# Selective state-space scan followed by an int8-quantized linear layer with residual

A Trainium2 kernel in raw Bass, and a series of changes to it. Each change is traced through the code, then its result is given.

The kernel walks 32 chunks of 512 tokens, and `schedule` splits each chunk into 64 slots, with work for the next chunk (`pre`) and the previous one (`post`) placed between the slots of the current one. In `pre`, a chunk is normalized, projected, and turned into a softplus step size in `DEL`. In `main`, the scalar engine forms decay factors in `A`, the tensor engine transposes `DB` into PSUM, and the vector engine scans each of 16 states and accumulates into `X`. In `post`, the result is normalized again, rounded to integers with a magic constant, multiplied by the quantized weight in `wqb`, rescaled, and added to `X` with a bias before the store. Five engine queues run in parallel, and counted semaphores order them; buffers rotate by chunk or state index.

## The inputs

The reference program's inputs, by name, type and shape:

~~~text
L0_attn_x: float32 [8, 2048, 512]
L0_attn_A_log: float32 [512, 16]
L0_attn_D: float32 [512]
L0_attn_x_proj_w: float32 [96, 512]
L0_attn_dt_proj_w: float32 [512, 64]
L0_attn_dt_proj_b: float32 [512]
L0_ffn_weight_q: int8 [512, 512]
L0_ffn_weight_scale: float32 [512]
L0_ffn_bias: float32 [512]
~~~

## The kernel

This version passes the check below.

~~~python
import concourse.bass as bass
from concourse import mybir
from contextlib import ExitStack
def build(nc, x, a_log, d_skip, wxp, wdt, dt_b, wq, ws, bias, out):
    fp32 = mybir.dt.float32
    bf16 = mybir.dt.bfloat16
    int32 = mybir.dt.int32
    int64 = mybir.dt.int64
    ALU = mybir.AluOpType
    ACT = mybir.ActivationFunctionType
    AX = mybir.AxisListType
    B, LB, D, NS = 8, 2048, 512, 16
    L = 512
    T = L // 128
    KB = D // 128
    NCH = B * LB // L
    CPB = LB // L
    NSL = NS * 4
    MAGIC = 12582912.0
    NX = 4
    xf = x.rearrange("b l d -> (b l) d")
    of = out.rearrange("b l d -> (b l) d")
    ctx = ExitStack()
    with ctx:
        def sb(name, shape, dt=fp32):
            return ctx.enter_context(nc.sbuf_tensor(name, shape, dt))
        def ps(name, shape, dt=fp32):
            return ctx.enter_context(nc.psum_tensor(name, shape, dt))
        def sem(name):
            return ctx.enter_context(nc.semaphore(name))
        X = [sb(f"X{i}", [128, T, D]) for i in range(NX)]
        XN = [sb(f"XN{i}", [128, T, D]) for i in range(2)]
        DEL = [sb(f"DEL{i}", [128, KB, L]) for i in range(2)]
        XT = sb("XT", [128, KB, L])
        XP = sb("XP", [96, L])
        BC = [sb(f"BC{i}", [128, T, 32]) for i in range(2)]
        Z = sb("Z", [128, KB, L])
        E = sb("E", [128, KB, L])
        TMP = sb("TMP", [128, 2, D])
        A = [sb(f"A{i}", [128, KB, L]) for i in range(3)]
        DB = [sb(f"DB{i}", [128, T, D]) for i in range(3)]
        CAR = sb("CAR", [128, NS, KB])
        C = sb("C", [128, T, D])
        Q = sb("Q", [128, T, D], bf16)
        QT = sb("QT", [128, T, KB, 128], bf16)
        O = sb("O", [128, 2, D])
        ST = [sb(f"ST{i}", [128, T, 6]) for i in range(2)]
        MV = [sb(f"MV{i}", [128, T, 2]) for i in range(2)]
        SM = [sb(f"SM{i}", [128, 8, T]) for i in range(2)]
        AM = sb("AM", [128, 4, T])
        ones = sb("ones", [128, 128])
        eps = sb("eps", [128, 1])
        idf = sb("idf", [128, 128])
        idb = sb("idb", [128, 128], bf16)
        wqb = sb("wqb", [128, KB, D], bf16)
        wxs = sb("wxs", [128, KB, 96])
        wds = sb("wds", [64, D])
        dbs = sb("dbs", [128, KB])
        al = sb("al", [128, KB, NS])
        ae = sb("ae", [128, KB, NS])
        an = sb("an", [128, KB, NS])
        dsk = sb("dsk", [128, D])
        wsb = sb("wsb", [128, D])
        bib = sb("bib", [128, D])
        PB = [ps(f"PB{i}", [128, L]) for i in range(2)]
        PH = [ps(f"PH{i}", [128, D]) for i in range(2)]
        PM = [ps(f"PM{i}", [128, 512]) for i in range(2)]
        PQ = [ps(f"PQ{i}", [128, 512]) for i in range(2)]
        s_w = sem("s_w")
        s_w2 = sem("s_w2")
        s_xl = [sem(f"s_xl{i}") for i in range(NX)]
        s_out = [sem(f"s_out{i}") for i in range(NX)]
        s_cst = sem("s_cst")
        s_id = sem("s_id")
        s_one = sem("s_one")
        s_ae = sem("s_ae")
        s_an = sem("s_an")
        s_wb = sem("s_wb")
        s_db = sem("s_db")
        s_car = sem("s_car")
        s_exp = sem("s_exp")
        s_tb = sem("s_tb")
        s_th = sem("s_th")
        s_scan = sem("s_scan")
        s_acc = sem("s_acc")
        s_bn = [sem(f"s_bn{i}") for i in range(2)]
        s_ag = [sem(f"s_ag{i}") for i in range(2)]
        s_rs = [sem(f"s_rs{i}") for i in range(2)]
        s_lv = [sem(f"s_lv{i}") for i in range(2)]
        s_nw = [sem(f"s_nw{i}") for i in range(2)]
        s_xn = sem("s_xn")
        s_dm = sem("s_dm")
        s_ax = sem("s_ax")
        s_xt = sem("s_xt")
        s_xe = sem("s_xe")
        s_xp = sem("s_xp")
        s_xpe = sem("s_xpe")
        s_bct = sem("s_bct")
        s_bce = sem("s_bce")
        s_dt = sem("s_dt")
        s_z = sem("s_z")
        s_zc = sem("s_zc")
        s_e = sem("s_e")
        s_ln = sem("s_ln")
        s_del = sem("s_del")
        s_dlt = sem("s_dlt")
        s_du = sem("s_du")
        s_c = sem("s_c")
        s_am = sem("s_am")
        s_k = sem("s_k")
        s_t = sem("s_t")
        s_cl = sem("s_cl")
        s_q = sem("s_q")
        s_qt = sem("s_qt")
        s_qe = sem("s_qe")
        s_mm = sem("s_mm")
        s_o = sem("s_o")
        s_yb = sem("s_yb")
        s_fin = sem("s_fin")
        block = ctx.enter_context(nc.Block())
        def schedule(main, pre, post, first, last):
            for k in range(-1, NCH + 1):
                for slot in range(NSL):
                    if 0 <= k < NCH:
                        main(k, slot)
                    elif k == NCH and slot < 4 and last:
                        last(slot)
                    if k + 1 < NCH:
                        for f in pre.get(slot, ()):
                            f(k + 1)
                    if k - 1 >= 0:
                        for f in post.get(slot, ()):
                            f(k - 1)
        def at(table, slot, f, *args):
            table.setdefault(slot, []).append(lambda p: f(p, *args))
        def car_done(s):
            n = 0
            full, k = divmod(s, NS)
            n = (full - full // CPB) * NS
            if full % CPB != CPB - 1:
                n += k + 1
            return n
        @block.sync
        def _(sp):
            def load(k):
                i = k % NX
                if k >= NX:
                    sp.wait_ge(s_out[i], 16 * (k // NX))
                sp.dma_start(X[i][:, :, :], xf[k * L:(k + 1) * L, :].rearrange("(t p) d -> p t d", p=128))\
                  .then_inc(s_xl[i], 16)
            load(0)
            sp.dma_start(wxs[:, :, :], wxp.rearrange("(k p) e -> p k e", p=128)).then_inc(s_w, 16)
            sp.dma_start(wds[:, :], wdt).then_inc(s_w, 16)
            sp.dma_start(dbs[:, :], dt_b).then_inc(s_w, 16)
            sp.dma_start(al[:, :, :], a_log.rearrange("(k p) n -> p k n", p=128)).then_inc(s_w, 16)
            sp.dma_start(dsk[:, :], d_skip.partition_broadcast(128)).then_inc(s_w, 16)
            load(1)
            for h, stage in enumerate((C, E)):
                sp.dma_start(stage[:, :, :].rearrange("p t d -> p (t d)").bitcast(int64).rearrange("p (k o) -> p k o", k=2),
                             wq[256 * h:256 * h + 256, :].rearrange("(k p) o -> p k o", p=128)).then_inc(s_w2, 16)
            sp.dma_start(wsb[:, :], ws.partition_broadcast(128)).then_inc(s_w2, 16)
            sp.dma_start(bib[:, :], bias.partition_broadcast(128)).then_inc(s_w2, 16)
            load(2)
            load(3)
            for k in range(NCH):
                sp.wait_ge(s_fin, T * (k + 1))
                sp.dma_start(of[k * L:(k + 1) * L, :].rearrange("(t p) d -> p t d", p=128), X[k % NX][:, :, :])\
                  .then_inc(s_out[k % NX], 16)
                if k + NX < NCH:
                    load(k + NX)
            for i in range(NX):
                sp.wait_ge(s_out[i], 16 * ((NCH - 1 - i) // NX + 1))
        @block.gpsimd
        def _(gp):
            gp.memset(ones[:, :], 1.0).then_inc(s_one, 1)
            gp.memset(eps[:, :], 1e-5).then_inc(s_one, 1)
            gp.wait_ge(s_one, 2)
            gp.affine_select(out=idf[:, :], in_=ones[:, :], compare_op=ALU.is_equal, fill=0.0,
                             base=0, pattern=[[-1, 128]], channel_multiplier=1).then_inc(s_id, 1)
            gp.wait_ge(s_id, 1)
            gp.tensor_copy(idb[:, :], idf[:, :]).then_inc(s_id, 1)
            gp.wait_ge(s_ae, 1)
            gp.tensor_scalar(an[:, :, :], ae[:, :, :], -1.0, 1.0, ALU.mult, ALU.mult).then_inc(s_an, 1)
            def state(s):
                k, n = divmod(s, NS)
                if n == 0:
                    gp.wait_ge(s_du, T * (k + 1))
                    gp.wait_ge(s_bce, k + 1)
                if s >= 3:
                    gp.wait_ge(s_tb, 4 * (s - 3) + 4)
                for j in range(T):
                    i = gp.tensor_scalar(DB[s % 3][:, j, :], XN[k % 2][:, j, :], BC[k % 2][:, j, n:n + 1], 1.0,
                                         ALU.mult, ALU.mult)
                i.then_inc(s_db, 1)
            def carry(s):
                k, n = divmod(s, NS)
                if k % CPB != CPB - 1:
                    gp.wait_ge(s_scan, 4 * (s + 1))
                    gp.tensor_copy(CAR[:, n, :], A[s % 3][:, :, L - 1]).then_inc(s_car, 1)
            def main(k, slot):
                if slot % 4:
                    return
                s = NS * k + slot // 4
                if s == 0:
                    state(0)
                if s + 1 < NS * NCH and (s + 1) % NS:
                    state(s + 1)
                if s >= 1:
                    carry(s - 1)
            def newton(p, w):
                m, sm, c0 = MV[w], SM[w], 5 * p
                gp.wait_ge(s_rs[w], p + 1)
                gp.tensor_tensor(sm[:, 2, :], sm[:, 0, :], sm[:, 0, :], ALU.mult).then_inc(s_nw[w], 1)
                gp.tensor_scalar(sm[:, 1, :], m[:, :, 1], 1e-5, 1.0, ALU.add, ALU.mult).then_inc(s_nw[w], 1)
                gp.wait_ge(s_nw[w], c0 + 2)
                gp.tensor_tensor(sm[:, 3, :], sm[:, 2, :], sm[:, 1, :], ALU.mult).then_inc(s_nw[w], 1)
                gp.wait_ge(s_nw[w], c0 + 3)
                gp.tensor_scalar(sm[:, 4, :], sm[:, 3, :], -0.5, 1.5, ALU.mult, ALU.add).then_inc(s_nw[w], 1)
                gp.tensor_scalar(sm[:, 6, :], m[:, :, 0], -1.0, 1.0, ALU.mult, ALU.mult)
                gp.wait_ge(s_nw[w], c0 + 4)
                gp.tensor_tensor(sm[:, 5, :], sm[:, 0, :], sm[:, 4, :], ALU.mult).then_inc(s_nw[w], 1)
            def xn(p, j):
                if j == 0:
                    gp.wait_ge(s_nw[0], 5 * p + 5)
                    if p >= 2:
                        gp.wait_ge(s_db, NS * (p - 1))
                gp.tensor_scalar(XN[p % 2][:, j, :], X[p % NX][:, j, :], SM[0][:, 6, j:j + 1],
                                 SM[0][:, 5, j:j + 1], ALU.add, ALU.mult).then_inc(s_xn, 1)
            def skip(p, j):
                gp.wait_ge(s_xn, T * p + j + 1)
                n = T * p + j
                if n >= 2:
                    gp.wait_ge(s_ax, n - 1)
                if n == 0:
                    gp.wait_ge(s_w, 80)
                gp.tensor_tensor(TMP[:, j % 2, :], XN[p % 2][:, j, :], dsk[:, :], ALU.mult).then_inc(s_dm, 1)
                gp.wait_ge(s_dm, n + 1)
                gp.tensor_tensor(X[p % NX][:, j, :], X[p % NX][:, j, :], TMP[:, j % 2, :], ALU.add).then_inc(s_ax, 1)
            def magic(p, j):
                n = T * p + j
                gp.wait_ge(s_k, 4 * p + 4)
                gp.tensor_scalar(C[:, j, :], C[:, j, :], AM[:, 3, j:j + 1], MAGIC, ALU.mult, ALU.add).then_inc(s_t, 1)
            def addbias(p, j):
                n = T * p + j
                if n == 0:
                    gp.wait_ge(s_w2, 64)
                gp.wait_ge(s_c, n + 1)
                gp.tensor_tensor(X[p % NX][:, j, :], X[p % NX][:, j, :], bib[:, :], ALU.add).then_inc(s_yb, 1)
            def final(p, j):
                n = T * p + j
                gp.wait_ge(s_o, n + 1)
                gp.wait_ge(s_yb, n + 1)
                gp.tensor_tensor(X[p % NX][:, j, :], X[p % NX][:, j, :], O[:, j % 2, :], ALU.add).then_inc(s_fin, 1)
            pre, post = {}, {}
            at(pre, 7, newton, 0)
            for j in range(T):
                at(pre, 8 + j, xn, j)
                at(pre, 13 + 3 * j, skip, j)
                at(post, 27 + 2 * j, magic, j)
                at(post, 36 + 2 * j, addbias, j)
                at(post, 50 + 3 * j, final, j)
            at(post, 11, newton, 1)
            at(pre, 63, lambda p: state(NS * p) if p > 0 else None)
            def last(slot):
                if slot == 0:
                    carry(NS * NCH - 1)
            schedule(main, pre, post, None, last)
        @block.scalar
        def _(act):
            act.preload_act_table_set("natural_log_exp_and_others")
            act.wait_ge(s_w, 80)
            act.activation(ae[:, :, :], al[:, :, :], ACT.Exp).then_inc(s_ae, 1)
            def main(k, slot):
                s = NS * k + slot // 4
                n, g = s % NS, slot % 4
                if n == 0:
                    act.wait_ge(s_del, KB * k + g + 1)
                    if k == 0:
                        act.wait_ge(s_an, 1)
                if g == 0 and s >= 3:
                    act.wait_ge(s_th, 4 * (s - 2))
                    act.wait_ge(s_car, car_done(s - 3))
                act.activation(A[s % 3][:, g, :], DEL[k % 2][:, g, :], ACT.Exp, scale=an[:, g, n:n + 1])\
                   .then_inc(s_exp, 1)
            def root(p, w):
                act.wait_ge(s_ag[w], T * (p + 1))
                if p >= 1:
                    act.wait_ge(s_nw[w], 5 * p)
                if p == 0 and w == 0:
                    act.wait_ge(s_one, 2)
                act.activation(SM[w][:, 7, :], MV[w][:, :, 1], ACT.Ln, bias=eps[:, 0:1]).then_inc(s_lv[w], 1)
                act.wait_ge(s_lv[w], p + 1)
                act.activation(SM[w][:, 0, :], SM[w][:, 7, :], ACT.Exp, scale=-0.5).then_inc(s_rs[w], 1)
            def xt_out(p, g):
                n = KB * p + g
                act.wait_ge(s_xt, n + 1)
                if g == 0 and p >= 1:
                    act.wait_ge(s_xp, p)
                act.activation(XT[:, g, :], PM[g % 2][:, :], ACT.Copy).then_inc(s_xe, 1)
            def xp_out(p):
                act.wait_ge(s_xp, p + 1)
                if p >= 1:
                    act.wait_ge(s_dt, KB * p)
                act.activation(XP[:, :], PM[0][0:96, :], ACT.Copy).then_inc(s_xpe, 1)
            def bc_out(p):
                act.wait_ge(s_bct, p + 1)
                if p >= 2:
                    act.wait_ge(s_db, NS * (p - 1))
                    act.wait_ge(s_acc, 4 * NS * (p - 1))
                act.activation(BC[p % 2][:, :, :], PM[1][:, :].rearrange("p (t e) -> p t e", t=T)[:, :, 64:96],
                               ACT.Copy).then_inc(s_bce, 1)
            def z_out(p, g):
                n = KB * p + g
                act.wait_ge(s_dt, n + 1)
                if g == 0 and p >= 1:
                    act.wait_ge(s_del, KB * p)
                act.activation(Z[:, g, :], PM[g % 2][:, :], ACT.Identity, bias=dbs[:, g:g + 1]).then_inc(s_z, 1)
            def sp_exp(p, g):
                n = KB * p + g
                act.wait_ge(s_zc, n + 1)
                act.activation(E[:, g, :], E[:, g, :], ACT.Exp).then_inc(s_e, 1)
            def sp_ln(p, g):
                n = KB * p + g
                act.wait_ge(s_e, n + 1)
                act.activation(E[:, g, :], E[:, g, :], ACT.Ln, bias=1.0).then_inc(s_ln, 1)
            def centre(p, j):
                n = T * p + j
                if j == 0:
                    act.wait_ge(s_nw[1], 5 * p + 5)
                    act.wait_ge(s_wb, 2)
                    if p >= 1:
                        act.wait_ge(s_q, T * p)
                act.activation(C[:, j, :], X[p % NX][:, j, :], ACT.Identity, bias=SM[1][:, 6, j:j + 1]).then_inc(s_c, 1)
            def quant(p, j):
                n = T * p + j
                act.wait_ge(s_cl, n + 1)
                if j == 0 and p >= 1:
                    act.wait_ge(s_qt, T * p)
                act.activation(Q[:, j, :], C[:, j, :], ACT.Copy, bias=-MAGIC).then_inc(s_q, 1)
            def qt_out(p, j):
                n = T * p + j
                act.wait_ge(s_qt, n + 1)
                if j == 0 and p >= 1:
                    act.wait_ge(s_mm, T * p)
                act.activation(QT[:, j, :, :].rearrange("p k l -> p (k l)"),
                               PQ[j % 2][:, :].bitcast(bf16)[:, 0:512], ACT.Copy).then_inc(s_qe, 1)
            pre, post = {}, {}
            at(pre, 5, root, 0)
            at(post, 9, root, 1)
            for g in range(KB):
                at(pre, 14 + 2 * g, xt_out, g)
                at(pre, 33 + 2 * g, z_out, g)
                at(pre, 37 + 2 * g, sp_exp, g)
                at(pre, 39 + 2 * g, sp_ln, g)
            at(pre, 27, xp_out)
            at(pre, 30, bc_out)
            for j in range(T):
                at(post, 14 + j, centre, j)
                at(post, 31 + 2 * j, quant, j)
                at(post, 34 + 2 * j, qt_out, j)
            schedule(main, pre, post, None, None)
        @block.tensor
        def _(pe):
            pe.wait_ge(s_id, 2)
            def tb(s, g):
                if g == 0:
                    pe.wait_ge(s_db, s + 1)
                n = 4 * s + g
                if n >= 2:
                    pe.wait_ge(s_scan, n - 1)
                for j in range(T):
                    i = pe.transpose(PB[n % 2][:, j * 128:(j + 1) * 128], DB[s % 3][:, j, g * 128:(g + 1) * 128],
                                     idf[:, :])
                i.then_inc(s_tb, 1)
            def th(s, j):
                if j == 0:
                    pe.wait_ge(s_scan, 4 * s + 4)
                n = 4 * s + j
                if n >= 2:
                    pe.wait_ge(s_acc, n - 1)
                for g in range(KB):
                    i = pe.transpose(PH[n % 2][:, g * 128:(g + 1) * 128], A[s % 3][:, g, j * 128:(j + 1) * 128],
                                     idf[:, :])
                i.then_inc(s_th, 1)
            def main(k, slot):
                s, g = NS * k + slot // 4, slot % 4
                tb(s, g)
                if s >= 1:
                    th(s - 1, g)
            def last(slot):
                th(NS * NCH - 1, slot)
            def x_t(p, g):
                if g == 0:
                    pe.wait_ge(s_xn, T * (p + 1))
                    if p >= 1:
                        pe.wait_ge(s_du, T * p)
                elif g >= 2:
                    pe.wait_ge(s_xe, KB * p + g - 1)
                for j in range(T):
                    i = pe.transpose(PM[g % 2][:, j * 128:(j + 1) * 128], XN[p % 2][:, j, g * 128:(g + 1) * 128],
                                     idf[:, :])
                i.then_inc(s_xt, 1)
            def x_p(p, g):
                if g == 0:
                    pe.wait_ge(s_xe, KB * (p + 1))
                    if p == 0:
                        pe.wait_ge(s_w, 80)
                i = pe.matmul(PM[0][0:96, :], wxs[:, g, :], XT[:, g, :], start=(g == 0), stop=(g == KB - 1))
                if g == KB - 1:
                    i.then_inc(s_xp, 1)
            def b_c(p):
                pe.wait_ge(s_xpe, p + 1)
                for j in range(T):
                    i = pe.transpose(PM[1][:, j * 128:j * 128 + 96], XP[:, j * 128:(j + 1) * 128], idf[0:96, 0:96])
                i.then_inc(s_bct, 1)
            def d_t(p, g):
                if g == 1:
                    pe.wait_ge(s_bce, p + 1)
                elif g >= 2:
                    pe.wait_ge(s_z, KB * p + g - 1)
                pe.matmul(PM[g % 2][:, :], wds[:, g * 128:(g + 1) * 128], XP[0:64, :], start=True, stop=True)\
                  .then_inc(s_dt, 1)
            def dl_t(p, j):
                if j == 0:
                    pe.wait_ge(s_del, KB * (p + 1))
                    pe.wait_ge(s_z, KB * (p + 1))
                elif j >= 2:
                    pe.wait_ge(s_du, T * p + j - 1)
                for g in range(KB):
                    i = pe.transpose(PM[j % 2][:, g * 128:(g + 1) * 128], DEL[p % 2][:, g, j * 128:(j + 1) * 128],
                                     idf[:, :])
                i.then_inc(s_dlt, 1)
            def q_t(p, j):
                n = T * p + j
                pe.wait_ge(s_q, n + 1)
                if j < 2 and p >= 1:
                    pe.wait_ge(s_o, T * p - 1 + j)
                elif j >= 2:
                    pe.wait_ge(s_qe, n - 1)
                for g in range(KB):
                    i = pe.transpose(PQ[j % 2][:, :].bitcast(bf16)[:, g * 128:(g + 1) * 128],
                                     Q[:, j, g * 128:(g + 1) * 128], idb[:, :])
                i.then_inc(s_qt, 1)
            def q_mm(p, j):
                n = T * p + j
                pe.wait_ge(s_qe, T * (p + 1) if j < 2 else n + 1)
                if j >= 2:
                    pe.wait_ge(s_o, n - 1)
                if n == 0:
                    pe.wait_ge(s_wb, 2)
                for g in range(KB):
                    i = pe.matmul(PQ[j % 2][:, :], QT[:, j, g, :], wqb[:, g, :], start=(g == 0), stop=(g == KB - 1))
                i.then_inc(s_mm, 1)
            pre, post = {}, {}
            for g in range(KB):
                at(pre, 12 + 2 * g, x_t, g)
                at(pre, 22 + g, x_p, g)
                at(pre, 31 + 2 * g, d_t, g)
            at(pre, 29, b_c)
            for j in range(T):
                at(pre, 51 + 2 * j, dl_t, j)
                at(post, 32 + 2 * j, q_t, j)
                at(post, 44 + 4 * j, q_mm, j)
            schedule(main, pre, post, None, last)
        @block.vector
        def _(dve):
            def weights(p):
                if p:
                    return
                dve.wait_ge(s_w2, 64)
                for h, stage in enumerate((C, E)):
                    low = stage[:, :, :].rearrange("p t d -> p (t d)").bitcast(int32)\
                        .rearrange("p (k o two) -> p k o two", k=2, two=2)[:, :, :, 0]
                    dve.tensor_copy(wqb[:, 2 * h:2 * h + 2, :], low).then_inc(s_wb, 1)
            def acc(s, j):
                k, n = divmod(s, NS)
                i = 4 * s + j
                dve.wait_ge(s_th, i + 1)
                if n == 0:
                    dve.wait_ge(s_ax, T * k + j + 1)
                else:
                    dve.wait_ge(s_acc, i - 3)
                dve.scalar_tensor_tensor(X[k % NX][:, j, :], PH[i % 2][:, :], BC[k % 2][:, j, NS + n:NS + n + 1],
                                         X[k % NX][:, j, :], ALU.mult, ALU.add).then_inc(s_acc, 1)
            def main(k, slot):
                s, g = NS * k + slot // 4, slot % 4
                n = s % NS
                dve.wait_ge(s_exp, 4 * s + g + 1)
                dve.wait_ge(s_tb, 4 * s + g + 1)
                init = 0.0
                if k % CPB:
                    if g == 0:
                        dve.wait_ge(s_car, car_done(s - NS))
                    init = CAR[:, n, g:g + 1]
                dve.tensor_tensor_scan(A[s % 3][:, g, :], A[s % 3][:, g, :], PB[(4 * s + g) % 2][:, :], init,
                                       ALU.mult, ALU.add).then_inc(s_scan, 1)
                if s >= 1:
                    acc(s - 1, g)
            def last(slot):
                acc(NS * NCH - 1, slot)
            def stats(p, w, j):
                if w == 0:
                    if j == 0:
                        dve.wait_ge(s_xl[p % NX], 16 * (p // NX + 1))
                else:
                    if j == 0:
                        dve.wait_ge(s_acc, 4 * NS * (p + 1))
                if j == 0 and p >= 1:
                    dve.wait_ge(s_nw[w], 5 * p)
                n = T * p + j
                dve.bn_stats(ST[w][:, j, :], X[p % NX][:, j, :]).then_inc(s_bn[w], 1)
                dve.wait_ge(s_bn[w], n + 1)
                dve.bn_aggr(MV[w][:, j, :], ST[w][:, j, :]).then_inc(s_ag[w], 1)
            def clamp(p, g):
                n = KB * p + g
                dve.wait_ge(s_z, n + 1)
                if n == 0:
                    dve.wait_ge(s_wb, 2)
                dve.tensor_scalar(E[:, g, :], Z[:, g, :], 40.0, None, ALU.min).then_inc(s_zc, 1)
            def delta(p, g):
                n = KB * p + g
                dve.wait_ge(s_ln, n + 1)
                if g == 0 and p >= 2:
                    dve.wait_ge(s_exp, 4 * NS * (p - 1))
                    dve.wait_ge(s_dlt, T * (p - 1))
                dve.tensor_tensor(DEL[p % 2][:, g, :], E[:, g, :], Z[:, g, :], ALU.max).then_inc(s_del, 1)
            def du(p, j):
                n = T * p + j
                dve.wait_ge(s_dlt, n + 1)
                if j == 0:
                    dve.wait_ge(s_ax, T * (p + 1))
                dve.tensor_tensor(XN[p % 2][:, j, :], PM[j % 2][:, :], XN[p % 2][:, j, :], ALU.mult).then_inc(s_du, 1)
            def amax(p, j):
                dve.wait_ge(s_c, T * p + j + 1)
                dve.tensor_reduce(AM[:, 0, j:j + 1], C[:, j, :], AX.X, ALU.max, apply_absolute_value=True)\
                   .then_inc(s_am, 1)
            def scales(p):
                dve.wait_ge(s_am, T * (p + 1))
                if p >= 1:
                    dve.wait_ge(s_o, T * p)
                dve.tensor_tensor(AM[:, 1, :], AM[:, 0, :], SM[1][:, 5, :], ALU.mult).then_inc(s_k, 1)
                dve.wait_ge(s_k, 4 * p + 1)
                dve.tensor_scalar(AM[:, 2, :], AM[:, 1, :], 1e-6, 1.0 / 127.0, ALU.max, ALU.mult).then_inc(s_k, 1)
                dve.wait_ge(s_k, 4 * p + 2)
                dve.reciprocal(AM[:, 3, :], AM[:, 2, :]).then_inc(s_k, 1)
                dve.wait_ge(s_k, 4 * p + 3)
                dve.tensor_tensor(AM[:, 3, :], AM[:, 3, :], SM[1][:, 5, :], ALU.mult).then_inc(s_k, 1)
            def clip(p, j):
                dve.wait_ge(s_t, T * p + j + 1)
                dve.tensor_scalar(C[:, j, :], C[:, j, :], MAGIC + 127.0, MAGIC - 128.0, ALU.min, ALU.max)\
                   .then_inc(s_cl, 1)
            def scale_out(p, j):
                n = T * p + j
                dve.wait_ge(s_mm, n + 1)
                if n >= 2:
                    dve.wait_ge(s_fin, n - 1)
                dve.scalar_tensor_tensor(O[:, j % 2, :], PQ[j % 2][:, :], AM[:, 2, j:j + 1], wsb[:, :],
                                         ALU.mult, ALU.mult).then_inc(s_o, 1)
            pre, post = {}, {}
            for j in range(T):
                at(pre, j, stats, 0, j)
                at(post, 4 + j, stats, 1, j)
                at(pre, 35 + 2 * j, clamp, j)
                at(pre, 45 + j, delta, j)
                at(pre, 52 + 2 * j, du, j)
                at(post, 18 + 2 * j, amax, j)
                at(post, 29 + 2 * j, clip, j)
                at(post, 46 + 4 * j, scale_out, j)
            at(post, 26, scales)
            at(pre, 20, weights)
            schedule(main, pre, post, None, last)
_INS = ["x", "a_log", "d_skip", "wxp", "wdt", "dt_b", "wq", "ws", "bias"]
def kernel(L0_attn_x, L0_attn_A_log, L0_attn_D, L0_attn_x_proj_w, L0_attn_dt_proj_w, L0_attn_dt_proj_b,
           L0_ffn_weight_q, L0_ffn_weight_scale, L0_ffn_bias):
    import numpy as _np
    import concourse.bacc as _bacc
    from concourse import mybir as _mybir
    from concourse.bass_utils import run_bass_kernel_spmd as _run
    nc = _bacc.Bacc("TRN2", target_bir_lowering=False, num_devices=1)
    host = [L0_attn_x, L0_attn_A_log, L0_attn_D, _np.asarray(L0_attn_x_proj_w).T, _np.asarray(L0_attn_dt_proj_w).T,
            _np.asarray(L0_attn_dt_proj_b).reshape(4, 128).T, _np.asarray(L0_ffn_weight_q).T, L0_ffn_weight_scale, L0_ffn_bias]
    arrays, args = {}, []
    for name, a in zip(_INS, host):
        a = _np.ascontiguousarray(a)
        if a.dtype.kind in "iu":
            a = a.astype(_np.int64)
        arrays[f"in_{name}"] = a
        args.append(nc.dram_tensor(f"in_{name}", a.shape, _mybir.dt.from_np(a.dtype), kind="ExternalInput").ap())
    o = nc.dram_tensor("out_0", (8, 2048, 512), _mybir.dt.float32, kind="ExternalOutput").ap()
    build(nc, *args, o)
    r = _run(nc, [arrays], core_ids=[0])
    return r.results[0]["out_0"]
~~~

## The check

Each version is built for the chip and then run in the instruction-level simulator with its race detector on. The run must end, and the outputs must be finite and agree with the reference within bounds. A version can fail by a data race (a PSUM bank conflict among them), a semaphore race, a deadlock, NaN or inf, wrong values, a read of memory that it has not written, or a refusal by the build. The simulator fills memory that was never written with NaN and refuses most reads of bytes that still belong to an earlier tile.

## Change 1, to the kernel above

~~~diff
--- before.py
+++ after.py
@@ -4,8 +4,6 @@
 def build(nc, x, a_log, d_skip, wxp, wdt, dt_b, wq, ws, bias, out):
     fp32 = mybir.dt.float32
     bf16 = mybir.dt.bfloat16
-    int32 = mybir.dt.int32
-    int64 = mybir.dt.int64
     ALU = mybir.AluOpType
     ACT = mybir.ActivationFunctionType
     AX = mybir.AxisListType
@@ -52,6 +50,7 @@
         eps = sb("eps", [128, 1])
         idf = sb("idf", [128, 128])
         idb = sb("idb", [128, 128], bf16)
+        wqi = sb("wqi", [128, KB, D], mybir.dt.int8)
         wqb = sb("wqb", [128, KB, D], bf16)
         wxs = sb("wxs", [128, KB, 96])
         wds = sb("wds", [64, D])
@@ -155,9 +154,7 @@
             sp.dma_start(al[:, :, :], a_log.rearrange("(k p) n -> p k n", p=128)).then_inc(s_w, 16)
             sp.dma_start(dsk[:, :], d_skip.partition_broadcast(128)).then_inc(s_w, 16)
             load(1)
-            for h, stage in enumerate((C, E)):
-                sp.dma_start(stage[:, :, :].rearrange("p t d -> p (t d)").bitcast(int64).rearrange("p (k o) -> p k o", k=2),
-                             wq[256 * h:256 * h + 256, :].rearrange("(k p) o -> p k o", p=128)).then_inc(s_w2, 16)
+            sp.dma_start(wqi[:, :, :], wq.rearrange("(k p) o -> p k o", p=128)).then_inc(s_w2, 16)
             sp.dma_start(wsb[:, :], ws.partition_broadcast(128)).then_inc(s_w2, 16)
             sp.dma_start(bib[:, :], bias.partition_broadcast(128)).then_inc(s_w2, 16)
             load(2)
@@ -243,7 +240,7 @@
             def addbias(p, j):
                 n = T * p + j
                 if n == 0:
-                    gp.wait_ge(s_w2, 64)
+                    gp.wait_ge(s_w2, 48)
                 gp.wait_ge(s_c, n + 1)
                 gp.tensor_tensor(X[p % NX][:, j, :], X[p % NX][:, j, :], bib[:, :], ALU.add).then_inc(s_yb, 1)
             def final(p, j):
@@ -327,7 +324,6 @@
                 n = T * p + j
                 if j == 0:
                     act.wait_ge(s_nw[1], 5 * p + 5)
-                    act.wait_ge(s_wb, 2)
                     if p >= 1:
                         act.wait_ge(s_q, T * p)
                 act.activation(C[:, j, :], X[p % NX][:, j, :], ACT.Identity, bias=SM[1][:, 6, j:j + 1]).then_inc(s_c, 1)
@@ -447,7 +443,7 @@
                 if j >= 2:
                     pe.wait_ge(s_o, n - 1)
                 if n == 0:
-                    pe.wait_ge(s_wb, 2)
+                    pe.wait_ge(s_wb, 1)
                 for g in range(KB):
                     i = pe.matmul(PQ[j % 2][:, :], QT[:, j, g, :], wqb[:, g, :], start=(g == 0), stop=(g == KB - 1))
                 i.then_inc(s_mm, 1)
@@ -464,14 +460,8 @@
             schedule(main, pre, post, None, last)
         @block.vector
         def _(dve):
-            def weights(p):
-                if p:
-                    return
-                dve.wait_ge(s_w2, 64)
-                for h, stage in enumerate((C, E)):
-                    low = stage[:, :, :].rearrange("p t d -> p (t d)").bitcast(int32)\
-                        .rearrange("p (k o two) -> p k o two", k=2, two=2)[:, :, :, 0]
-                    dve.tensor_copy(wqb[:, 2 * h:2 * h + 2, :], low).then_inc(s_wb, 1)
+            dve.wait_ge(s_w2, 48)
+            dve.tensor_copy(wqb[:, :, :], wqi[:, :, :]).then_inc(s_wb, 1)
             def acc(s, j):
                 k, n = divmod(s, NS)
                 i = 4 * s + j
@@ -514,8 +504,6 @@
             def clamp(p, g):
                 n = KB * p + g
                 dve.wait_ge(s_z, n + 1)
-                if n == 0:
-                    dve.wait_ge(s_wb, 2)
                 dve.tensor_scalar(E[:, g, :], Z[:, g, :], 40.0, None, ALU.min).then_inc(s_zc, 1)
             def delta(p, g):
                 n = KB * p + g
@@ -567,7 +555,6 @@
                 at(post, 29 + 2 * j, clip, j)
                 at(post, 46 + 4 * j, scale_out, j)
             at(post, 26, scales)
-            at(pre, 20, weights)
             schedule(main, pre, post, None, last)
 _INS = ["x", "a_log", "d_skip", "wxp", "wdt", "dt_b", "wq", "ws", "bias"]
 def kernel(L0_attn_x, L0_attn_A_log, L0_attn_D, L0_attn_x_proj_w, L0_attn_dt_proj_w, L0_attn_dt_proj_b,
@@ -582,8 +569,6 @@
     arrays, args = {}, []
     for name, a in zip(_INS, host):
         a = _np.ascontiguousarray(a)
-        if a.dtype.kind in "iu":
-            a = a.astype(_np.int64)
         arrays[f"in_{name}"] = a
         args.append(nc.dram_tensor(f"in_{name}", a.shape, _mybir.dt.from_np(a.dtype), kind="ExternalInput").ap())
     o = nc.dram_tensor("out_0", (8, 2048, 512), _mybir.dt.float32, kind="ExternalOutput").ap()
~~~

The change loads the quantized weight in its host integer type into a new int8 buffer `wqi`, and converts it to `wqb` with one vector copy instead of staging int64 data in `C` and `E`. Two things are to be checked: whether the host array's element type and layout match `wqi`, and whether every remaining wait on `s_w2` and `s_wb` names a count that the new increments reach.

`in_wq` is declared through `from_np(a.dtype)`, and without the int64 conversion it keeps the host's 8-bit type, the type of `wqi`; the copy on `sp` casts nothing. `wq` is transposed on the host, so `"(k p) o -> p k o"` gives [128, 4, 512], the shape of `wqi`. Row 128g+p lands in `wqb[:, g, :]`, the feature block that `QT[:, j, g, :]` carries. Integers from -128 to 127 are exact in bf16.

Three DMAs raise `s_w2` by 16 each: `wqi`, `wsb` and `bib`. Their sum is 48, the count named in `addbias` and at the top of the vector block. Ahead of them `load(0)` and `load(1)` wait for nothing, since `k < NX`.

One `tensor_copy` raises `s_wb` to 1, and `q_mm` waits for 1 before it reads `wqb`. `scale_out` reads `wsb` behind the vector engine's own wait for 48. `C` and `E` hold no staged weights here, so `centre` and `clamp` first write buffers with no pending reader, and every count is reached.

Verdict: it passes the check.

Result: the version passed the check.

## Change 2, on top of change 1

~~~diff
--- before.py
+++ after.py
@@ -504,6 +504,8 @@
             def clamp(p, g):
                 n = KB * p + g
                 dve.wait_ge(s_z, n + 1)
+                if n == 0:
+                    dve.wait_ge(s_wb, 2)
                 dve.tensor_scalar(E[:, g, :], Z[:, g, :], 40.0, None, ALU.min).then_inc(s_zc, 1)
             def delta(p, g):
                 n = KB * p + g
~~~

The change makes the first `clamp` on the vector engine wait for `s_wb` to reach 2 before it writes `E`. Two things are to be checked: whether the increments of `s_wb` issued ahead of that `clamp` add up to 2, and whether `sp_exp`, `sp_ln` and `delta` receive the `s_zc`, `s_e` and `s_ln` counts that follow from that `clamp`.

One `tensor_copy` at the top of the vector block raises `s_wb` by 1, and it is issued once. When the vector engine enters its schedule the count is at most 1 and has no further increment to come. `clamp(0, 0)`, at pre slot 35 with k = -1, now waits for 2, so the vector queue parks there.

`clamp` is the source of `s_zc`, which stays 0. On the scalar engine `z_out(0, 0)` and `z_out(0, 1)` pass, then `sp_exp(0, 0)` at slot 37 waits for `s_zc` at 1. `sp_ln` is queued behind it, so `s_e` and `s_ln` stay 0. `delta` needs `s_ln`, and it also stands behind `clamp` in the vector engine's in-order queue, so `s_del` stays 0.

The rest follows. The tensor engine passes its `d_t` calls and parks at `dl_t(0, 0)`, which waits for `s_del` at 4. `du` is behind `clamp`, so gpsimd's `state(0)` waits for `s_du` at 4. `s_fin` stays 0 and the sync queue's first store waits for 4. No engine can move.

Verdict: it deadlocks.

Result: the version deadlocked.

~~~text
DeadlockException: Deadlock detected!
simulate(): machine quiescent with 23 timeline(s) still parked — deadlock:
  core 0 I-11586: parked on SemWait { wait: SyncWait { sync_type: semaphore, id: 147, ant_name: Some("s_del"), wait_mode: sem_ge_imm, wait_value: Some(4), wait_reg: None }, receive_overhead_ns: 12 }
  core 0 I-233: parked on SemWait { wait: SyncWait { sync_type: semaphore, id: 149, ant_name: Some("s_du"), wait_mode: sem_ge_imm, wait_value: Some(4), wait_reg: None }, receive_overhead_ns: 8 }
  core 0 I-36362: parked on SemWait { wait: SyncWait { sync_type: semaphore, id: 115, ant_name: Some("s_wb"), wait_mode: sem_ge_imm, wait_value: Some(2), wait_reg: None }, receive_overhead_ns: 7 }
[cut]
~~~

## Change 3, on top of change 1

~~~diff
--- before.py
+++ after.py
@@ -233,6 +233,13 @@
                 gp.tensor_tensor(TMP[:, j % 2, :], XN[p % 2][:, j, :], dsk[:, :], ALU.mult).then_inc(s_dm, 1)
                 gp.wait_ge(s_dm, n + 1)
                 gp.tensor_tensor(X[p % NX][:, j, :], X[p % NX][:, j, :], TMP[:, j % 2, :], ALU.add).then_inc(s_ax, 1)
+            def delta(p, g):
+                n = KB * p + g
+                gp.wait_ge(s_ln, n + 1)
+                if g == 0 and p >= 2:
+                    gp.wait_ge(s_exp, 4 * NS * (p - 1))
+                    gp.wait_ge(s_dlt, T * (p - 1))
+                gp.tensor_tensor(DEL[p % 2][:, g, :], E[:, g, :], Z[:, g, :], ALU.max).then_inc(s_del, 1)
             def magic(p, j):
                 n = T * p + j
                 gp.wait_ge(s_k, 4 * p + 4)
@@ -253,6 +260,7 @@
             for j in range(T):
                 at(pre, 8 + j, xn, j)
                 at(pre, 13 + 3 * j, skip, j)
+                at(pre, 45 + j, delta, j)
                 at(post, 27 + 2 * j, magic, j)
                 at(post, 36 + 2 * j, addbias, j)
                 at(post, 50 + 3 * j, final, j)
@@ -528,7 +536,7 @@
                     dve.wait_ge(s_o, T * p)
                 dve.tensor_tensor(AM[:, 1, :], AM[:, 0, :], SM[1][:, 5, :], ALU.mult).then_inc(s_k, 1)
                 dve.wait_ge(s_k, 4 * p + 1)
-                dve.tensor_scalar(AM[:, 2, :], AM[:, 1, :], 1e-6, 1.0 / 127.0, ALU.max, ALU.mult).then_inc(s_k, 1)
+                dve.tensor_scalar(AM[:, 2, :], AM[:, 1, :], 1e-6, 127.0, ALU.max, ALU.divide).then_inc(s_k, 1)
                 dve.wait_ge(s_k, 4 * p + 2)
                 dve.reciprocal(AM[:, 3, :], AM[:, 2, :]).then_inc(s_k, 1)
                 dve.wait_ge(s_k, 4 * p + 3)
@@ -549,7 +557,6 @@
                 at(pre, j, stats, 0, j)
                 at(post, 4 + j, stats, 1, j)
                 at(pre, 35 + 2 * j, clamp, j)
-                at(pre, 45 + j, delta, j)
                 at(pre, 52 + 2 * j, du, j)
                 at(post, 18 + 2 * j, amax, j)
                 at(post, 29 + 2 * j, clip, j)
~~~

The change moves `delta` from the vector engine to gpsimd at the same slots, and makes `scales` divide by 127.0 instead of multiplying by its reciprocal. Two things are to be checked: whether the waits around gpsimd's `delta` order all accesses to `DEL`, `E` and `Z` without closing a cycle, and whether the `ALU.divide` form builds and leaves the intended scale in `AM[:, 2, :]`.

`sp_ln` raises `s_ln` behind `s_e`, `s_zc` and `s_z`, so gpsimd's `delta` finds `E` and `Z` written. The next `z_out` waits for `s_del` at `KB * p` before it overwrites `Z`, and `clamp` follows through `s_z`. For `p >= 2`, `DEL[p % 2]` is rewritten after `s_exp` at 64(p - 1) and `s_dlt` at 4(p - 1). What `s_ln` needs from gpsimd in `pre` is `newton` and `xn` at slots 7 to 11, ahead of `delta` at 45 to 48. The ordering holds and closes no cycle.

In `scales`, a maximum with 1e-6 divided by 127.0 is the same scale as the product with 1/127, up to rounding. It belongs to the vector block, which is traced after the gpsimd block.

The instruction in `delta` decides. `DEL`, `E` and `Z` all take the fp32 default of `sb`, and the op is `ALU.max`. For a floating-point output the Pool engine's two-tensor op has no max; every other `gp.tensor_tensor` in the kernel is a mult or an add. Tracing meets `delta(0, 0)` at k = -1, slot 45, and the build refuses it there, ahead of the vector block.

Verdict: the build refuses it.

Result: the version was refused by the build.

~~~text
AssertionError: tensor_tensor on nc.gpsimd: max with in0 dt.float32, in1 dt.float32 and out dt.float32 has no Pool-engine datapath: with a floating-point out the Pool engine runs only pow, or add, subtract and mult on floating-point inputs (neuron-cc: NCC_IBIR766 "the Pool engine only supports pow/add/subtract/mult for float TensorTensor", or NCC_IXCG966 / NCC_IXCG083 when in0 is a 32- or 64-bit integer); use nc.vector.tensor_tensor
  line 272, in _: schedule(main, pre, post, None, last)
  line 129, in schedule: f(k + 1)
  line 134, in <lambda>: table.setdefault(slot, []).append(lambda p: f(p, *args))
  line 242, in delta: gp.tensor_tensor(DEL[p % 2][:, g, :], E[:, g, :], Z[:, g, :], ALU.max).then_inc(s_del, 1)
~~~
